# A change to a kernel

A Trainium2 kernel in raw Bass. Each change is traced through the code before it is run; then its result is given, and at the end why.

## The inputs

From the reference program:

~~~python
kernel_name = 'mk_adaln_d1_jaxref_r4_f33fa8'
_drawn_inputs = setup_inputs
def setup_inputs(seed: int=0):
    np.random.seed(seed)
    _w = jnp.asarray
    def _L0_attn_setup():
        import jax, jax.numpy as jnp
        import numpy as np
        B, T, C, H = (4, 1024, 512, 16)
        Dh = C // H
        def _feature_map(x):
            return jax.nn.elu(x) + 1.0
        key = jax.random.key(seed)
        ks = jax.random.split(key, 7)
        s = 0.02
        return {'x': jax.random.normal(ks[0], (B, T, C), dtype=jnp.float32), 'cos': jax.random.uniform(ks[1], (T, Dh), dtype=jnp.float32), 'sin': jax.random.uniform(ks[2], (T, Dh), dtype=jnp.float32), 'Wq': jax.random.normal(ks[3], (C, C), dtype=jnp.float32) * s, 'Wk': jax.random.normal(ks[4], (C, C), dtype=jnp.float32) * s, 'Wv': jax.random.normal(ks[5], (C, C), dtype=jnp.float32) * s, 'Wo': jax.random.normal(ks[6], (C, C), dtype=jnp.float32) * s}
    _L0_attn_in = _L0_attn_setup()
    def _L0_ffn_setup():
        import jax, jax.numpy as jnp
        import numpy as np
        IN_F, OUT_F = (512, 512)
        N_EXPERTS, RANK, TOP_K = (8, 128, 2)
        key = jax.random.key(seed)
        k_x, k_r, k_a, k_b = jax.random.split(key, 4)
        hidden_states = jax.random.normal(k_x, (4, 1024, IN_F), dtype=jnp.float32)
        router_w = jax.random.normal(k_r, (IN_F, N_EXPERTS), dtype=jnp.float32) * IN_F ** (-0.5)
        Wa = jax.random.normal(k_a, (N_EXPERTS, IN_F, RANK), dtype=jnp.float32) * IN_F ** (-0.5)
        Wb = jax.random.normal(k_b, (N_EXPERTS, RANK, OUT_F), dtype=jnp.float32) * RANK ** (-0.5)
        return {'hidden_states': hidden_states, 'router_w': router_w, 'Wa': Wa, 'Wb': Wb}
    _L0_ffn_in = _L0_ffn_setup()
    _L0_c = _w((lambda *s: np.random.randn(*s).astype(np.float32) * 0.05)(2, 512))
    _L0_wmod = _w((lambda *s: np.random.randn(*s).astype(np.float32) * 0.05)(512, 6 * 512) * 512 ** (-0.5))
    _d = {'L0_attn_x': _L0_attn_in['x'], 'L0_attn_cos': _L0_attn_in['cos'], 'L0_attn_sin': _L0_attn_in['sin'], 'L0_attn_Wq': _L0_attn_in['Wq'], 'L0_attn_Wk': _L0_attn_in['Wk'], 'L0_attn_Wv': _L0_attn_in['Wv'], 'L0_attn_Wo': _L0_attn_in['Wo'], 'L0_ffn_router_w': _L0_ffn_in['router_w'], 'L0_ffn_Wa': _L0_ffn_in['Wa'], 'L0_ffn_Wb': _L0_ffn_in['Wb'], 'L0_c': _L0_c, 'L0_wmod': _L0_wmod}
    _x0 = _d['L0_attn_x']
    _d['L0_attn_x'] = jax.random.normal(jax.random.fold_in(jax.random.key(seed), 1), (2, 1024, 512), dtype=_x0.dtype)
    del _x0
    return _d
def setup_inputs(seed=0):
    import zlib
    import numpy as np
    out = dict(_drawn_inputs(seed))
    spreads = {}
    factors = {'L0_attn_Wq': 8.0, 'L0_attn_Wk': 8.0, 'L0_attn_Wv': 6.904, 'L0_attn_Wo': 7.57}
    for name, (base, spread) in spreads.items():
        noise = np.random.default_rng([zlib.crc32(name.encode()), seed]).standard_normal(out[name].shape)
        drawn = base * np.exp(spread * noise) if base else spread * noise
        out[name] = jnp.asarray(drawn.astype(out[name].dtype))
    for name, factor in factors.items():
        out[name] = (out[name] * factor).astype(out[name].dtype)
    return out
~~~

## The kernel

This version passes the check below. Parts that the changes do not touch are left out, as marked.

~~~python
from contextlib import ExitStack
import concourse.bass as bass
from concourse import mybir
ALU = mybir.AluOpType
ACT = mybir.ActivationFunctionType
AX = mybir.AxisListType
F32 = mybir.dt.float32
F32R = mybir.dt.float32r
U32 = mybir.dt.uint32
P = 128
LN_EPS = 1e-5
DEN_EPS = 1e-6
# ... lines 13 to 15 left out
CA, SA, SB, CB, GA, GB = range(6)
IN_WMOD = [1, 0, 3, 4, 2, 5]
Q, K, V = range(3)
def adaln_block(nc, x, c_cols, wq, wk, wv, wo, router, wa, wb, wmod, out):
    TOK, C = x.shape
    B = c_cols.shape[2]
    E, R, _ = wb.shape
    KC = C // P
    NT = TOK // P
    TB = NT // B
# ... lines 26 to 35 left out
    ROW = C * 4
    WQKV_AT = BASE
    WO_AT = WQKV_AT + 2 * 3 * KC * ROW
    XQ_AT = WO_AT + KC * ROW
    U_AT = XQ_AT + NT * ROW
    WA_AT = U_AT + 2 * B * KC * ROW
    MODS_AT = WA_AT + 2 * KC * NB * ROW
    STAGE_AT = MODS_AT + 6 * B * ROW
    SMALL_AT = STAGE_AT + 13 * ROW
    def at(name, shape, dt, offset):
# ... lines 46 to 52 stand in the diff
    BLOCKS = 2 * TG + E - 1
# ... lines 54 to 66 stand in the diff
    y_blk = block_row("y_blk", YBLK, C)
    part_0 = at("part_0", [P, TG, C], F32, U_AT)
    part_1 = at("part_1", [P, TG, C], F32, U_AT + TG * ROW)
    assert block_end[0] <= XQ_AT
    wo_f = at("wo_f", [P, KC, C], F32, WO_AT)
    xq = at("xq", [P, NT, C], F32, XQ_AT)
    m_hi = at("m_hi", [P, B, KC, C], F32R, U_AT)
# ... lines 74 to 81 stand in the diff
    def stage(name, n, dt=F32, rows=1, shape=None):
        return at(name, shape or [P, rows * C], dt, STAGE_AT + n * ROW)
# ... lines 84 to 97 left out
    TAB_AT = STAGE_AT + 7 * ROW
    ex_le = at("ex_le", [P, BLOCKS, E], F32, TAB_AT)
    ex_start = at("ex_start", [P, BLOCKS, E], F32, TAB_AT + 768)
    ex_own = at("ex_own", [P, BLOCKS, E], F32, TAB_AT + 2 * 768)
# ... lines 102 to 105 left out
    def small(name, shape, dt=F32):
        n = 1
        for d in shape[1:]:
            n *= d
        t = at(name, shape, dt, small_end[0])
        small_end[0] += -(-n * 4 // 32) * 32
        return t
    ident = small("ident", [P, P])
# ... lines 114 to 122 left out
    expert_no = small("expert_no", [P, E])
# ... lines 124 to 128 left out
    mean_var_2 = small("mean_var_2", [P, 2])
    var_eps_2 = small("var_eps_2", [P, 1])
    rstd_2 = small("rstd_2", [P, 1])
# ... lines 132 to 134 left out
    sq_sum = small("sq_sum", [P, 1])
# ... lines 136 to 142 left out
    ratio = small("ratio", [P, 1])
    ratio_1 = small("ratio_1", [P, 1])
    before_it = small("before_it", [P, P])
    counting = small("counting", [P, 32], U32)
    count_f = small("count_f", [P, 32])
    steps_128 = small("steps_128", [P, E])
    row_no = small("row_no", [P, 1])
# ... lines 150 to 156 stand in the diff
    picked = small("picked", [P, 2, E])
    slot = small("slot", [P, ROWS, 2], U32)
    slot_f = small("slot_f", [P, 2])
    ex_count = small("ex_count", [P, E])
    ex_blocks = small("ex_blocks", [P, E])
    ex_end = small("ex_end", [P, E])
    blk_expert_f = small("blk_expert_f", [P, BLOCKS])
# ... lines 164 to 176 stand in the diff
        banks = [ctx.enter_context(nc.psum_tensor(f"bank{n}", [P, C], F32)) for n in range(8)]
# ... lines 178 to 182 left out
        misc_ps, t_ps, attn_ps = banks[5], banks[6], banks[7]
        xT_ps, y_ps, up_ps = banks[0], banks[1], banks[2]
        logit_ps, pos_ps, total_ps = misc_ps[:, 0:E], misc_ps[:, 16:16 + E], misc_ps[:, 32:32 + E]
        def sem(name):
            return ctx.enter_context(nc.semaphore(name))
        c_in, wo_in, router_in, wa_in, wb_in = (sem(s) for s in ("c_in", "wo_in", "router_in", "wa_in", "wb_in"))
# ... lines 189 to 212 left out
        sq_ready, sq_floored, norm_ready = sem("sq_ready"), sem("sq_floored"), sem("norm_ready")
        h2_scaled, h2_ready, h2_transposed, h2T_ready = (sem(s) for s in ("h2_scaled", "h2_ready", "h2_transposed", "h2T_ready"))
        logit_mm, logits_ready, top2_step, gap_ready, ratio_ready = (
            sem(s) for s in ("logit_mm", "logits_ready", "top2_step", "gap_ready", "ratio_ready"))
# ... lines 217 to 237 stand in the diff
            if not (isinstance(value, int) and value <= 0):
# ... lines 239 to 243 left out
        def cols(j, width=P):
# ... lines 245 to 256 stand in the diff
        def in_all(eng, sems, upto, each=16):
            for r, s in enumerate(sems):
                n = len(range(r, upto, len(sems)))
                if n:
                    eng.wait_ge(s, each * n)
        def part_of(j, lag):
            t = (j - PARTS_FROM - lag) // 2
            return t if (j - PARTS_FROM - lag) % 2 == 0 and 0 <= t < TG else None
# ... lines 265 to 269 left out
        def _(sp):
# ... lines 271 to 287 left out
            for n in (CB, GA, GB):
                load_wmod(n).then_inc(wmod_in, 16)
            load_wo(0)
# ... lines 291 to 300 stand in the diff
                sp.wait_ge(qz_ready, n + 1)
                wait(sp, x1_ready, n - 1)
                sp.dma_start(xq[:, n, :], x_t[:, n, :]).then_inc(x_again[n % 2], 16)
# ... lines 304 to 351 stand in the diff
                if part_of(j, 7) is not None:
# ... lines 353 to 364 left out
        def _(pool):
            nc.gpsimd.memset(ident[:], 1.0).then_inc(const_step, 1)
            pool.wait_ge(const_step, 1)
            nc.gpsimd.affine_select(out=ident[:], in_=ident[:], compare_op=ALU.is_equal, fill=0.0, base=0,
                                    pattern=[[-1, P]], channel_multiplier=1).then_inc(ident_ready, 1)
            pool.wait_ge(ident_ready, 1)
            pool.wait_ge(const_ready, CONSTANTS)
            def routing_constants():
# ... lines 373 to 392 stand in the diff
                wait_apart(pool, pool_passed, h_ready, m)
                nc.gpsimd.tensor_scalar(var_eps[:], mean_var[:, 1:2], LN_EPS, None, ALU.add).then_inc(var_ready, 1)
# ... lines 395 to 438 left out
            def inverse_norm(n):
                pool.wait_ge(sq_ready, n + 1)
                wait_apart(pool, pool_passed, logits_ready, n)
                nc.gpsimd.tensor_scalar(sq_floor[:], sq_sum[:], NORM_FLOOR * NORM_FLOOR, None, ALU.max).then_inc(sq_floored, 1)
# ... lines 443 to 469 stand in the diff
                a, b, c = SLOT_BATCHES.get(i, NO_SLOTS)
# ... lines 471 to 475 left out
                if i and i % TG == 0:
# ... lines 477 to 498 stand in the diff
            act.wait_ge(c_in, 16)
            nc.scalar.activation(exp_c[:], c_sb[:], ACT.Exp, scale=-1.0).then_inc(c_exp, 1)
# ... lines 501 to 558 left out
            def sum_k_out(b):
# ... lines 560 to 570 stand in the diff
                    nc.scalar.activation(m_hi[:, b, j, :], m_ps[b][j][:], ACT.Copy).then_inc(m_hi_ready, 1)
# ... lines 572 to 574 left out
            act.wait_ge(wmod_in, 16 * 3)
# ... lines 576 to 584 stand in the diff
            phi_parts_k(TB)
# ... lines 586 to 590 left out
            def copy_h2T(n):
                act.wait_ge(h2_transposed, n + 1)
                wait(act, logit_mm, n)
                nc.scalar.activation(h2T[:], t_ps[:], ACT.Copy).then_inc(h2T_ready, 1)
# ... lines 595 to 606 stand in the diff
            def copy_xT(s):
                act.wait_ge(xT_mm, s + 1)
                wait(act, up_mm, s - 1)
                nc.scalar.activation(xT_blk[:, s % 2, :], xT_ps[:], ACT.Copy).then_inc(xT_ready, 1)
            def copy_up(s):
# ... lines 612 to 625 stand in the diff
                    act.wait_ge(x1_ready, NT)
                for half, dst in ((0, part_0), (1, part_1)):
# ... lines 628 to 643 stand in the diff
                if t == NT - 1:
# ... lines 645 to 677 stand in the diff
                    load_parts(part_of(j, 0))
            in_all(act, blk_out, NBLK)
            act.wait_ge(out_ready, TG)
# ... lines 681 to 683 left out
        def _(dve):
# ... lines 685 to 856 left out
            def add_attention(n):
                dve.wait_ge(attn_mm, n + 1)
                dve.wait_ge(x_again[n % 2], rounds(n, 2))
                nc.vector.tensor_tensor(xq[:, n, :], xq[:, n, :], attn_ps[:], ALU.add).then_inc(x1_ready, 1)
                dve.wait_ge(x1_ready, n + 1)
# ... lines 862 to 873 stand in the diff
                dve.wait_ge(logit_mm, n + 1)
                dve.wait_ge(norm_ready, n + 1)
                nc.vector.tensor_scalar(logits[:], logit_ps, inv_norm[:, 0:1], None, ALU.mult).then_inc(logits_ready, 1)
                dve.wait_ge(logits_ready, n + 1)
                nc.vector.max(out=top[:], in_=logits[:]).then_inc(top2_step, 1)
                dve.wait_ge(top2_step, base + 1)
                nc.vector.max_index(top_at[:], top[:], logits[:]).then_inc(top2_step, 1)
                nc.vector.tensor_tensor(gap[:], top[:, 1:2], top[:, 0:1], ALU.subtract).then_inc(gap_ready, 1)
                dve.wait_ge(top2_step, base + 2)
                nc.vector.tensor_copy(top_at_f[:], top_at[:, 0:2]).then_inc(top2_step, 1)
                dve.wait_ge(top2_step, base + 3)
                nc.vector.tensor_tensor(own[:], expert_no[:].unsqueeze(1).broadcast_to((P, 2, E)),
                                        top_at_f[:].unsqueeze(2).broadcast_to((P, 2, E)), ALU.is_equal).then_inc(own_ready, 1)
# ... lines 887 to 900 stand in the diff
                nc.vector.tensor_tensor(picked[:], own[:], pos_ps.unsqueeze(1).broadcast_to((P, 2, E)),
                                        ALU.mult).then_inc(picked_ready, 1)
                nc.vector.tensor_tensor(cum[:], cum[:], own_sum[:], ALU.add).then_inc(cum_ready, 1)
                dve.wait_ge(picked_ready, n + 1)
                nc.vector.tensor_reduce(slot_f[:], picked[:], AX.X, ALU.add).then_inc(slot_summed, 1)
                dve.wait_ge(slot_summed, n + 1)
                nc.vector.tensor_copy(slot[:, n % ROWS, :], slot_f[:]).then_inc(slot_ready, 1)
            def make_tables(g):
# ... lines 909 to 926 left out
                nc.vector.tensor_reduce(blk_expert_f[:], ex_le[:], AX.X, ALU.add).then_inc(table_step, 1)
                nc.vector.tensor_tensor(ex_start[:], ex_end[:].unsqueeze(1).broadcast_to(blocks), ex_le[:],
# ... lines 929 to 989 stand in the diff
                    statistics(t + 1, xq[:, t + 1, :])
# ... lines 991 to 1004 stand in the diff
                    modulate(t + 1, xq[:, t + 1, :], mods[:, CA, 1, :], mods[:, SA, 1, :])
# ... lines 1006 to 1028 stand in the diff
            rest_of_hT(TB + 1)
            rest_of_qz(0)
# ... lines 1031 to 1044 stand in the diff
            finish(TG - 1)
            for n in range(TG, NT):
                finish_last(n)
        @block.tensor
        def _(pe):
# ... lines 1050 to 1183 left out
            def transpose_h2(n):
                pe.wait_ge(h2_ready, n + 1)
# ... lines 1186 to 1192 stand in the diff
                wait(pe, picked_ready, n)
                if n % TG == 0 and n:
                    pe.wait_ge(table_step, TABLE * (n // TG - 1) + 1)
                for k in range(KC):
                    last = mm(logit_ps, h2T[:, cols(k)], router_raw[:, k, :], start=(k == 0), stop=(k == KC - 1))
                last.then_inc(logit_mm, 1)
            def positions(n):
                pe.wait_ge(own_ready, 2 * n + 2)
                if n + n // TG:
                    pe.wait_ge(cum_ready, n + n // TG)
                mm(pos_ps, before_it[:], own_sum[:], start=True, stop=False)
                mm(pos_ps, ones[:], cum[:], start=False, stop=True).then_inc(pos_mm, 1)
# ... lines 1205 to 1208 left out
            def transpose_block(s):
                pe.wait_ge(blk_in[s % XBLK], rounds(s, XBLK))
                wait(pe, xT_ready, s)
                for k in range(KC):
# ... lines 1213 to 1222 stand in the diff
                    last = mm(up_ps[:, cols(0)], wa_blk[:, s % WBLK, cols(k)], xT_blk[:, s % 2, cols(k)],
# ... lines 1224 to 1234 left out
            def block_slot(s):
                if s % BLOCKS == 0:
                    pe.wait_ge(tables_ready, s // BLOCKS + 1)
                    transpose_block(s)
                if (s + 1) % BLOCKS:
                    transpose_block(s + 1)
                block_up(s)
                if s % BLOCKS:
                    block_down(s - 1, expert.pop(s - 1))
                expert[s] = expert_of(s)
            def step(i):
                a, b, c = SLOT_BATCHES.get(i, NO_SLOTS)
                t = i + TB + 1
                if t < NT:
# ... lines 1249 to 1267 stand in the diff
                    times_v(t)
                    if t + 1 < NT:
                        transpose_h(t + 1)
# ... lines 1271 to 1284 stand in the diff
            transpose_h(TB + 1)
# ... lines 1286 to 1326 left out
~~~

## The check

Each version is built for the chip and then run in the instruction-level simulator with its race detector on. The run must end, and the outputs must be finite and agree with the reference within bounds. A version can fail by a data race, a semaphore race, a deadlock, NaN or inf, wrong values, a read of memory that it has not written, or a refusal by the build. The simulator fills memory that was never written with NaN and refuses most reads of bytes that still belong to an earlier tile.

## Change 1, to the kernel above

~~~diff
--- before.py
+++ after.py
@@ -46,7 +46,7 @@
         return nc.alloc_sbuf_tensor_at(name, shape, dt, offset=offset)
     w_hi = at("w_hi", [P, 3, KC, C], F32R, WQKV_AT)
     w_lo = at("w_lo", [P, 3, KC, C], F32R, WQKV_AT + 3 * KC * ROW)
-    ROWLEN = C + 2
+    META = 4
     G = 2
     TG = NT // G
     CAP = TG * P
@@ -54,13 +54,14 @@
     NBLK = G * BLOCKS
     wb_f = at("wb_f", [P, E * C], F32, WQKV_AT)
     BLOCK_AT = WQKV_AT + E * ROW
-    XBLK, WBLK, YBLK = 5, 3, 3
+    XBLK, WBLK, YBLK, MBLK = 5, 3, 3, 6
     block_end = [BLOCK_AT]
     def block_row(name, n, width, dt=F32):
         t = at(name, [P, n, width], dt, block_end[0])
         block_end[0] += -(-n * width * 4 // 32) * 32
         return t
-    x_blk = block_row("x_blk", XBLK, ROWLEN)
+    x_blk = block_row("x_blk", XBLK, C)
+    meta_blk = block_row("meta_blk", NBLK, META)
     wa_blk = block_row("wa_blk", WBLK, KC * R)
     xT_blk = block_row("xT_blk", 2, C)
     upT_blk = block_row("upT_blk", 2, P)
@@ -74,8 +75,10 @@
     m_lo = at("m_lo", [P, B, KC, C], F32R, U_AT + B * KC * ROW)
     wa_f = at("wa_f", [P, KC, E * R], F32, WA_AT + KC * NB * ROW)
     ROWS = 3
-    rows = at("rows", [P, ROWS, 2, ROWLEN], F32, WA_AT)
-    h2T = at("h2T", [P, C], F32, WA_AT + 2 * ROWS * ROWLEN * 4 + 16)
+    rows = at("rows", [P, ROWS, C], F32, WA_AT)
+    h2T = at("h2T", [P, C], F32, WA_AT + ROWS * ROW)
+    t_sq = at("t_sq", [P, C], F32, WA_AT + (ROWS + 2) * ROW)
+    no_rows = at("no_rows", [P, G * (E + 1) * CAP // P, META], U32, WA_AT + (ROWS + 3) * ROW)
     wmod_raw = at("wmod_raw", [P, 6, KC, C], F32, U_AT)
     raw = at("w_raw", [P, 3, KC, C], F32, WQKV_AT + 3 * KC * ROW)
     mods = at("mods", [P, 6, B, C], F32, MODS_AT)
@@ -150,7 +153,8 @@
     base_u = small("base_u", [P, G * E], U32)
     base_row = small("base_row", [P, G, E])
     cum_init = small("cum_init", [P, G, E])
-    token_no = small("token_no", [P, 2, NT], U32)
+    token_no = small("token_no", [P, 2, NT, 2], U32)
+    meta = small("meta", [P, ROWS, 2, META])
     own = small("own", [P, 2, E])
     own_sum = small("own_sum", [P, E])
     cum = small("cum", [P, E])
@@ -164,13 +168,11 @@
     blk_first = small("blk_first", [P, BLOCKS])
     blk_off = small("blk_off", [P, BLOCKS])
     blk_row_f = small("blk_row_f", [P, BLOCKS])
-    blk_left = small("blk_left", [P, BLOCKS])
     blk_expert = small("blk_expert", [P, NBLK], U32)
     blk_row = small("blk_row", [P, NBLK], U32)
-    blk_mask = small("blk_mask", [P, NBLK], U32)
-    blk_to = small("blk_to", [P, NBLK], U32)
-    slots = nc.dram_tensor("slots", [G * E * CAP, ROWLEN], F32, kind="Internal").ap()
-    wa_by = nc.dram_tensor("wa_by", [E * P, KC * R], F32, kind="Internal").ap()
+    slots = nc.dram_tensor("slots", [G * (E + 1) * CAP, META], F32, kind="Internal").ap()
+    h_rows = [nc.dram_tensor(f"h_rows{g}", [TG * P, C], F32, kind="Internal").ap() for g in range(G)]
+    h_rows_t = [t.rearrange("(n p) c -> p n c", p=P) for t in h_rows]
     parts = nc.dram_tensor("parts", [2 * TOK, C], F32, kind="Internal").ap()
     parts_t = parts.rearrange("(n p) c -> p n c", p=P)
     with ExitStack() as ctx:
@@ -217,21 +219,23 @@
         own_ready, pos_mm, picked_ready, slot_ready, cum_ready = (
             sem(s) for s in ("own_ready", "pos_mm", "picked_ready", "slot_ready", "cum_ready"))
         slot_summed = sem("slot_summed")
-        weight_step, row_ends_ready, row_copied = sem("weight_step"), sem("row_ends_ready"), sem("row_copied")
-        filled = [sem(f"filled{g}") for g in range(G)]
+        weight_step, meta_ready = sem("weight_step"), sem("meta_ready")
+        filled = sem("filled")
+        h_stored = [sem(f"h_stored{n}") for n in range(ROWS)]
         scattered = [sem(f"scattered{n}") for n in range(ROWS)]
         route_step, route_consts = sem("route_step"), sem("route_consts")
-        total_mm, table_step, tables_left, tables_ready = (sem(s) for s in ("total_mm", "table_step", "tables_left", "tables_ready"))
+        total_mm, table_step, blk_row_ready, tables_ready = (
+            sem(s) for s in ("total_mm", "table_step", "blk_row_ready", "tables_ready"))
+        meta_in = [sem(f"meta_in{n}") for n in range(MBLK)]
         blk_in = [sem(f"blk_in{n}") for n in range(XBLK)]
         blk_out = [sem(f"blk_out{n}") for n in range(YBLK)]
         wa_copied = sem("wa_copied")
-        wa_sorted, wa_blk_in = sem("wa_sorted"), [sem(f"wa_blk_in{n}") for n in range(WBLK)]
         xT_mm, xT_ready, up_mm, up_ready = (sem(s) for s in ("xT_mm", "xT_ready", "up_mm", "up_ready"))
-        y_mm, y_ready, to_ready = (sem(s) for s in ("y_mm", "y_ready", "to_ready"))
+        y_mm, y_ready = sem("y_mm"), sem("y_ready")
         part_in = [sem(f"part_in{n}") for n in range(TG)]
         last_in = [[sem(f"last_in{n}_{half}") for half in range(2)] for n in range(TG // 2)]
         half_added = sem("half_added")
-        parts_added, parts_gated, out_ready = sem("parts_added"), sem("parts_gated"), sem("out_ready")
+        out_ready = sem("out_ready")
         sp_passed, pool_passed, dve_passed, act_passed, pe_passed = (
             sem(s) for s in ("sp_passed", "pool_passed", "dve_passed", "act_passed", "pe_passed"))
         def wait(eng, s, value):
@@ -245,12 +249,12 @@
             return slice(j * width, (j + 1) * width)
         def f32(t):
             return t.bitcast(F32)
-        ROUTE_CONSTS = 10
+        ROUTE_CONSTS = 9
         CONSTANTS = 7 + P // DH + E
-        TABLE = 15
-        SLOT_BATCHES = {9: (None, 0, 1), 10: (2, 3, 4), 11: (5, 6, 7), 12: (8, 9, 10), 13: (11, 12, 13), 14: (14, 15, 16),
-                        15: (17, 18, 19), 16: (20, 21, 22)}
-        NO_SLOTS = (None, None, None)
+        TABLE = 11
+        SLOT_BATCHES = {9: ((), (0,), (1,)), 10: ((2,), (3,), (4,)), 11: ((5,), (6,), (7,)), 12: ((8,), (9,), (10,)),
+                        13: ((11,), (12,), (13,)), 14: ((14,), (15,), (16,)), 15: ((17,), (18,), ()), 16: ((19,), (20, 21), (22,))}
+        NO_SLOTS = ((), (), ())
         PARTS_FROM = 4
         def rounds(s, n):
             return 16 * (s // n + 1)
@@ -291,10 +295,8 @@
             sp.dma_start(router_raw[:], router).then_inc(router_in, 16)
             sp.dma_start(wa_f[:], chunked(wa)).then_inc(wa_in, 16)
             sp.dma_start(xq[:, TB:NT, :], x_t[:, TB:NT, :]).then_inc(x_in[3], 16)
-            sp.wait_ge(wa_in, 16)
-            for k in range(KC):
-                sp.dma_start(wa_by.rearrange("(e p) (k r) -> p e k r", p=P, r=R)[:, :, k, :],
-                             wa_f[:, k, :].rearrange("p (e r) -> p e r", r=R)).then_inc(wa_sorted, 16)
+            sp.wait_ge(route_consts, ROUTE_CONSTS)
+            sp.dma_start(slots.rearrange("(p r) c -> p r c", p=P).bitcast(U32), no_rows[:]).then_inc(filled, 16)
             sp.wait_ge(m_mm, KC)
             load_wo(1)
             def reload_x(n):
@@ -304,48 +306,34 @@
             def store(n):
                 sp.wait_ge(out_ready, n + 1)
                 sp.dma_start(out_t[:, n, :], xq[:, n, :]).then_inc(out_done, 16)
-            def load_block(s):
+            def load_meta(s):
                 if s % BLOCKS == 0:
                     g = s // BLOCKS
                     sp.wait_ge(tables_ready, g + 1)
                     in_all(sp, scattered, TG * (g + 1), 32)
-                if s >= XBLK:
-                    sp.wait_ge(xT_mm, s - XBLK + 1)
-                    sp.wait_ge(to_ready, s - XBLK + 1)
-                    sp.wait_ge(y_ready, s - XBLK + 1)
-                first = sp.value_load(blk_row[0:1, s:s + 1], min_val=0, max_val=G * E * CAP - P)
-                sp.dma_start(x_blk[:, s % XBLK, :], slots[bass.ds(first, P), :]).then_inc(blk_in[s % XBLK], 16)
-            def load_wa(s):
-                if s == 0:
-                    sp.wait_ge(wa_sorted, 16 * KC)
-                if s >= WBLK:
-                    sp.wait_ge(up_mm, s - WBLK + 1)
-                e = sp.value_load(blk_expert[0:1, s:s + 1], min_val=0, max_val=E - 1)
-                sp.dma_start(wa_blk[:, s % WBLK, :], wa_by[bass.ds(e * P, P), :]).then_inc(wa_blk_in[s % WBLK], 16)
+                if s >= MBLK:
+                    sp.wait_ge(xT_mm, s - MBLK + 1)
+                first = sp.value_load(blk_row[0:1, s:s + 1], min_val=0, max_val=G * (E + 1) * CAP - P)
+                sp.dma_start(meta_blk[:, s, :], slots[bass.ds(first, P), :]).then_inc(meta_in[s % MBLK], 16)
             def load_ahead(s):
                 g = s // BLOCKS
                 if s % BLOCKS == 0:
-                    for t in range(3):
-                        load_block(s + t)
-                        if g == 0 and t < 2:
-                            load_wa(s + t)
-                if (s + 3) // BLOCKS == g:
-                    load_block(s + 3)
-                if g == 0 and (s + 2) // BLOCKS == g:
-                    load_wa(s + 2)
+                    for t in range(MBLK - 1):
+                        load_meta(s + t)
+                if (s + MBLK - 1) // BLOCKS == g:
+                    load_meta(s + MBLK - 1)
             for n in range(TB):
                 reload_x(n)
             sp.wait_ge(q_mm, NT)
             sp.dma_start(wb_f[:].rearrange("p (e c) -> p e c", c=C), wb.rearrange("e r c -> r e c")).then_inc(wb_in, 16)
             for i in range(TB - 1, NT + 1):
                 a, b, c = SLOT_BATCHES.get(i, NO_SLOTS)
-                if a is not None:
-                    load_ahead(a)
+                for s in a:
+                    load_ahead(s)
                 if i + 1 < NT:
                     reload_x(i + 1)
-                for s in (b, c):
-                    if s is not None:
-                        load_ahead(s)
+                for s in b + c:
+                    load_ahead(s)
             stored = 0
             for j in range(BLOCKS):
                 load_ahead(BLOCKS + j)
@@ -373,20 +361,23 @@
                 nc.gpsimd.affine_select(out=before_it[:], in_=ones[:], compare_op=ALU.is_gt, fill=0.0, base=0,
                                         pattern=[[1, P]], channel_multiplier=-1).then_inc(route_consts, 1)
                 nc.gpsimd.iota(counting[:], pattern=[[1, 32]], base=0, channel_multiplier=0).then_inc(route_step, 1)
-                nc.gpsimd.iota(base_u[:], pattern=[[CAP, G * E]], base=0, channel_multiplier=0).then_inc(route_step, 1)
-                nc.gpsimd.iota(token_no[:].rearrange("p k n -> p (k n)"), pattern=[[P, 2 * NT]], base=0,
+                nc.gpsimd.iota(base_u[:].rearrange("p (g e) -> p g e", e=E), pattern=[[(E + 1) * CAP, G], [CAP, E]], base=0, channel_multiplier=0).then_inc(route_step, 1)
+                nc.gpsimd.iota(token_no[:, 0, :, :], pattern=[[P, NT], [TOK, 2]], base=0,
                                channel_multiplier=1).then_inc(route_consts, 1)
+                nc.gpsimd.iota(token_no[:, 1, :, :].rearrange("p (g t) k -> p g t k", g=G), pattern=[[0, G], [P, TG], [0, 2]], base=0,
+                               channel_multiplier=1).then_inc(route_consts, 1)
+                nc.gpsimd.memset(no_rows[:], 0).then_inc(route_step, 1)
+                nc.gpsimd.memset(meta[:], 0.0).then_inc(route_consts, 1)
                 nc.gpsimd.memset(cum_init[:], 0.0).then_inc(route_step, 1)
-                nc.gpsimd.memset(blk_to[:], 2 * TOK).then_inc(route_consts, 1)
-                pool.wait_ge(route_step, 3)
+                pool.wait_ge(route_step, 4)
+                nc.gpsimd.memset(no_rows[:, :, 0:1], 2 * TOK).then_inc(route_consts, 1)
                 nc.gpsimd.tensor_copy(count_f[:], counting[:]).then_inc(route_consts, 1)
                 nc.gpsimd.tensor_copy(base_row[:].rearrange("p g e -> p (g e)"), base_u[:]).then_inc(route_consts, 1)
                 nc.gpsimd.tensor_copy(cum_init[0:1, :, :].rearrange("p g e -> p (g e)"), base_u[0:1, :]).then_inc(route_consts, 1)
-                pool.wait_ge(route_consts, 6)
-                nc.gpsimd.tensor_scalar(steps_128[:], count_f[:, 0:E], float(P), None, ALU.mult).then_inc(route_consts, 1)
-                nc.gpsimd.tensor_copy(row_no[:], token_no[:, 0, 0:1]).then_inc(route_consts, 1)
-                nc.gpsimd.tensor_copy(cum[:], cum_init[:, 0, :]).then_inc(route_consts, 1)
                 pool.wait_ge(route_consts, ROUTE_CONSTS - 1)
+                nc.gpsimd.tensor_scalar(steps_128[:], count_f[:, 0:E], float(P), None, ALU.mult).then_inc(route_step, 1)
+                nc.gpsimd.tensor_copy(cum[:], cum_init[:, 0, :]).then_inc(route_step, 1)
+                pool.wait_ge(route_step, 6)
                 pool.sem_inc(route_consts, 1)
             def inverse_std(m):
                 pool.wait_ge(stats_ready, m + 1)
@@ -443,27 +434,36 @@
                 pool.wait_ge(sq_floored, n + 1)
                 nc.gpsimd.tensor_tensor(inv_norm[:], sq_floor[:], minus_half[:], ALU.pow).then_inc(norm_ready, 1)
             def scatter_rows(n):
-                if n % TG == 0:
-                    pool.wait_ge(filled[n // TG], 16)
+                if n == 0:
+                    pool.wait_ge(filled, 16)
                 pool.wait_ge(slot_ready, n + 1)
-                pool.wait_ge(row_ends_ready, n + 1)
+                pool.wait_ge(meta_ready, n + 1)
                 for k in range(2):
-                    if k == 1:
-                        pool.wait_ge(row_copied, n + 1)
                     nc.gpsimd.indirect_dma_start(
                         out=slots[:, :], out_offset=bass.IndirectOffsetOnAxis(ap=slot[:, n % ROWS, k:k + 1], axis=0),
-                        in_=rows[:, n % ROWS, k, :], in_offset=None).then_inc(scattered[n % ROWS], 16)
+                        in_=meta[:, n % ROWS, k, :], in_offset=None).then_inc(scattered[n % ROWS], 16)
+            def gather_block(s):
+                if s % BLOCKS == 0:
+                    in_all(pool, h_stored, TG * (s // BLOCKS + 1))
+                pool.wait_ge(meta_in[s % MBLK], rounds(s, MBLK))
+                if s >= XBLK:
+                    pool.wait_ge(xT_mm, s - XBLK + 1)
+                nc.gpsimd.indirect_dma_start(
+                    out=x_blk[:, s % XBLK, :], out_offset=None, in_=h_rows[s // BLOCKS][:, :],
+                    in_offset=bass.IndirectOffsetOnAxis(ap=meta_blk[:, s, 1:2].bitcast(U32), axis=0)).then_inc(
+                        blk_in[s % XBLK], 16)
             def scatter_block(s):
                 pool.wait_ge(y_ready, s + 1)
-                pool.wait_ge(to_ready, s + 1)
                 nc.gpsimd.indirect_dma_start(
-                    out=parts[:, :], out_offset=bass.IndirectOffsetOnAxis(ap=blk_to[:, s:s + 1], axis=0),
+                    out=parts[:, :], out_offset=bass.IndirectOffsetOnAxis(ap=meta_blk[:, s, 0:1].bitcast(U32), axis=0),
                     in_=y_blk[:, s % YBLK, :], in_offset=None, bounds_check=2 * TOK - 1,
                     oob_is_err=False).then_inc(blk_out[s % YBLK], 16)
-            def add_parts(n):
-                pool.wait_ge(part_in[n], 32)
-                nc.gpsimd.tensor_tensor(part_0[:, n, :], part_0[:, n, :], part_1[:, n, :], ALU.add).then_inc(parts_added, 1)
             def block_slot(s):
+                if s % BLOCKS == 0:
+                    for t in range(3):
+                        gather_block(s + t)
+                if (s + 3) // BLOCKS == s // BLOCKS:
+                    gather_block(s + 3)
                 if s % BLOCKS:
                     scatter_block(s - 1)
             def step(i):
@@ -477,22 +477,19 @@
                     scatter_rows(i - 1)
                 if i < NT:
                     inverse_std_2(i)
-                for s in (a, b):
-                    if s is not None:
-                        block_slot(s)
+                for s in a + b:
+                    block_slot(s)
                 if i < NT:
                     inverse_norm(i)
                 if i >= 1 and i % TG:
                     scatter_rows(i - 1)
-                if c is not None:
-                    block_slot(c)
+                for s in c:
+                    block_slot(s)
             for i in range(NT + 1):
                 step(i)
             scatter_block(BLOCKS - 1)
             for j in range(BLOCKS):
                 block_slot(BLOCKS + j)
-                if part_of(j, 3) is not None:
-                    add_parts(part_of(j, 3))
             scatter_block(NBLK - 1)
         @block.scalar
         def _(act):
@@ -560,11 +557,6 @@
                 act.wait_ge(ksum_mm, b + 1)
                 act.wait_ge(h_ready, (b + 1) * TB)
                 nc.scalar.activation(mods[:, CA, b, :], ksum_ps[b][:], ACT.Copy).then_inc(ksum_ready, 1)
-            def fill_slots(g):
-                fill = 4
-                act.dma_start(slots[g * E * CAP:(g + 1) * E * CAP, :].rearrange("(p m r) c -> p m (r c)", p=P, r=fill),
-                              wa_f[:].rearrange("p k n -> p (k n)")[:, 0:fill * ROWLEN].unsqueeze(1).broadcast_to(
-                                  (P, E * CAP // P // fill, fill * ROWLEN))).then_inc(filled[g], 16)
             def split_m(b):
                 for j in range(KC):
                     act.wait_ge(m_mm, b * KC + j + 1)
@@ -576,9 +568,6 @@
             with act.Fori(2, 5) as t:
                 tile(t, t, d=B * t)
             tile(GA + 1, GA + 1)
-            act.wait_ge(wa_in, 16)
-            for g in range(G):
-                fill_slots(g)
             for i in (TB - 2, TB - 1):
                 tile(i)
             sum_k_out(0)
@@ -595,12 +584,9 @@
             def square_sum(n):
                 act.wait_ge(h2_ready, n + 1)
                 wait(act, norm_ready, n)
-                if n >= ROWS:
-                    act.wait_ge(scattered[n % ROWS], 32 * (n // ROWS))
-                nc.scalar.activation(rows[:, n % ROWS, 1, 0:C], rows[:, n % ROWS, 0, 0:C], ACT.Square, accum_out=sq_sum[:]).then_inc(sq_ready, 1)
-            def copy_row(n):
-                act.wait_ge(sq_ready, n + 1)
-                nc.scalar.activation(rows[:, n % ROWS, 1, 0:C], rows[:, n % ROWS, 0, 0:C], ACT.Copy).then_inc(row_copied, 1)
+                nc.scalar.activation(t_sq[:], rows[:, n % ROWS, :], ACT.Square, accum_out=sq_sum[:]).then_inc(sq_ready, 1)
+            def store_rows(n):
+                act.dma_start(h_rows_t[n // TG][:, n % TG, :], rows[:, n % ROWS, :]).then_inc(h_stored[n % ROWS], 16)
             def exp_gap(n):
                 act.wait_ge(gap_ready, n + 1)
                 nc.scalar.activation(ratio[:], gap[:], ACT.Exp).then_inc(ratio_ready, 1)
@@ -612,14 +598,14 @@
                 act.wait_ge(up_mm, s + 1)
                 wait(act, y_mm, s - 1)
                 nc.scalar.activation(upT_blk[:, s % 2, :], up_ps[:, cols(0)], ACT.Copy).then_inc(up_ready, 1)
-            def weigh_y(s):
-                if s >= BLOCKS:
-                    return
-                act.wait_ge(y_mm, s + 1)
-                if s >= YBLK:
-                    act.wait_ge(blk_out[s % YBLK], 16 * (s // YBLK))
-                nc.scalar.activation(y_blk[:, s % YBLK, :], y_ps[:], ACT.Copy,
-                                     scale=x_blk[:, s % XBLK, C + 1:C + 2]).then_inc(y_ready, 1)
+            def copy_wa(s):
+                if s >= WBLK:
+                    act.wait_ge(up_mm, s - WBLK + 1)
+                if s % BLOCKS == 0:
+                    act.wait_ge(tables_ready, s // BLOCKS + 1)
+                e = act.value_load(blk_expert[0:1, s:s + 1], min_val=0, max_val=E - 1)
+                nc.scalar.activation(wa_blk[:, s % WBLK, :].rearrange("p (k r) -> p k r", r=R),
+                                     wa_f[:, :, bass.ds(e * R, R)], ACT.Copy).then_inc(wa_copied, 1)
             def load_parts(n):
                 if n == 0:
                     in_all(act, blk_out, BLOCKS)
@@ -628,16 +614,19 @@
                     act.dma_start(dst[:, n, :], parts_t[:, half * NT + n, :]).then_inc(part_in[n], 16)
             def block_slot(s):
                 if s % BLOCKS == 0:
+                    copy_wa(s)
+                    copy_wa(s + 1)
                     copy_xT(s)
                 if (s + 1) % BLOCKS:
                     copy_xT(s + 1)
                 copy_up(s)
-                if s % BLOCKS:
-                    weigh_y(s - 1)
+                if (s + 2) // BLOCKS == s // BLOCKS:
+                    copy_wa(s + 2)
             def step(i):
                 a, b, c = SLOT_BATCHES.get(i, NO_SLOTS)
                 t = i + TB + 1
-                if i >= 1:
+                early = i % TG == 0
+                if i >= 1 and early:
                     exp_gap(i - 1)
                 if t < NT:
                     phi_parts_k(t)
@@ -645,33 +634,33 @@
                     sum_k_out(1)
                 if i + 1 < NT:
                     split_qz(i + 1)
-                if a is not None:
-                    block_slot(a)
+                if i >= 1 and not early:
+                    exp_gap(i - 1)
+                for s in a:
+                    block_slot(s)
                 if t < NT:
                     copy_v(t)
                 if i == TB - 1:
                     split_m(1)
-                if b is not None:
-                    block_slot(b)
+                for s in b:
+                    block_slot(s)
                 if i < NT:
                     square_sum(i)
+                    store_rows(i)
                 if t + 1 < NT:
                     split_hT(t + 1, (q_mm, t + 1))
                 if i < NT:
                     copy_h2T(i)
                 if t < NT:
                     phi_parts_q(t)
-                if i < NT:
-                    copy_row(i)
-                if c is not None:
-                    block_slot(c)
+                for s in c:
+                    block_slot(s)
             copy_v(TB)
             split_hT(TB + 1, (q_mm, TB + 1))
             split_qz(0)
             phi_parts_q(TB)
             for i in range(NT + 1):
                 step(i)
-            weigh_y(BLOCKS - 1)
             for j in range(BLOCKS):
                 block_slot(BLOCKS + j)
                 if part_of(j, 0) is not None:
@@ -862,12 +851,12 @@
             def modulate_2(n):
                 b = n // TB
                 if n >= ROWS:
-                    dve.wait_ge(scattered[n % ROWS], 32 * (n // ROWS))
-                nc.vector.scalar_tensor_tensor(out=rows[:, n % ROWS, 0, 0:C], in0=xq[:, n, :], scalar=mean_var_2[:, 0:1],
+                    dve.wait_ge(h_stored[n % ROWS], 16 * (n // ROWS))
+                nc.vector.scalar_tensor_tensor(out=rows[:, n % ROWS, :], in0=xq[:, n, :], scalar=mean_var_2[:, 0:1],
                                                in1=mods[:, CB, b, :], op0=ALU.subtract, op1=ALU.mult).then_inc(h2_scaled, 1)
                 dve.wait_ge(h2_scaled, n + 1)
                 dve.wait_ge(rstd2_ready, n + 1)
-                nc.vector.scalar_tensor_tensor(out=rows[:, n % ROWS, 0, 0:C], in0=rows[:, n % ROWS, 0, 0:C], scalar=rstd_2[:, 0:1],
+                nc.vector.scalar_tensor_tensor(out=rows[:, n % ROWS, :], in0=rows[:, n % ROWS, :], scalar=rstd_2[:, 0:1],
                                                in1=mods[:, SB, b, :], op0=ALU.mult, op1=ALU.add).then_inc(h2_ready, 1)
             def choose(n):
                 base = 3 * n
@@ -887,14 +876,16 @@
                 dve.wait_ge(own_ready, 2 * n + 1)
                 nc.vector.tensor_tensor(own_sum[:], own[:, 0, :], own[:, 1, :], ALU.add).then_inc(own_ready, 1)
             def end_rows(n):
+                if n >= ROWS:
+                    dve.wait_ge(scattered[n % ROWS], 32 * (n // ROWS))
                 dve.wait_ge(ratio_ready, n + 1)
                 nc.vector.tensor_scalar(ratio_1[:], ratio[:], 1.0, None, ALU.add).then_inc(weight_step, 1)
-                nc.vector.tensor_copy(rows[:, n % ROWS, :, C:C + 1].bitcast(U32), token_no[:, :, n:n + 1])
+                nc.vector.tensor_copy(meta[:, n % ROWS, :, 0:2].bitcast(U32), token_no[:, :, n, :].rearrange("p j k -> p k j"))
                 dve.wait_ge(weight_step, 2 * n + 1)
-                nc.vector.reciprocal(rows[:, n % ROWS, 0, C + 1:C + 2], ratio_1[:]).then_inc(weight_step, 1)
+                nc.vector.reciprocal(meta[:, n % ROWS, 0, 2:3], ratio_1[:]).then_inc(weight_step, 1)
                 dve.wait_ge(weight_step, 2 * n + 2)
-                nc.vector.tensor_tensor(rows[:, n % ROWS, 1, C + 1:C + 2], ratio[:], rows[:, n % ROWS, 0, C + 1:C + 2],
-                                        ALU.mult).then_inc(row_ends_ready, 1)
+                nc.vector.tensor_tensor(meta[:, n % ROWS, 1, 2:3], ratio[:], meta[:, n % ROWS, 0, 2:3],
+                                        ALU.mult).then_inc(meta_ready, 1)
             def find_slots(n):
                 g = n // TG
                 dve.wait_ge(pos_mm, n + 1)
@@ -929,61 +920,47 @@
                                         ALU.mult).then_inc(table_step, 1)
                 dve.wait_ge(table_step, first + 7)
                 nc.vector.tensor_reduce(blk_first[:], ex_start[:], AX.X, ALU.max).then_inc(table_step, 1)
-                nc.vector.tensor_tensor(ex_own[:], blk_expert_f[:].unsqueeze(2).broadcast_to(blocks),
-                                        expert_no[:].unsqueeze(1).broadcast_to(blocks), ALU.is_equal).then_inc(table_step, 1)
-                dve.wait_ge(table_step, first + 9)
+                dve.wait_ge(table_step, first + 8)
                 nc.vector.tensor_tensor(blk_off[:], count_f[:, 0:BLOCKS], blk_first[:], ALU.subtract).then_inc(table_step, 1)
-                nc.vector.tensor_tensor(ex_own[:], ex_own[:], ex_count[:].unsqueeze(1).broadcast_to(blocks),
-                                        ALU.mult).then_inc(table_step, 1)
-                nc.vector.tensor_scalar(blk_expert_f[:], blk_expert_f[:], float(E - 1), None, ALU.min).then_inc(table_step, 1)
-                dve.wait_ge(table_step, first + 12)
+                nc.vector.tensor_scalar(blk_expert[:, here], blk_expert_f[:], float(E - 1), None, ALU.min).then_inc(table_step, 1)
+                dve.wait_ge(table_step, first + 10)
                 nc.vector.tensor_scalar(blk_off[:], blk_off[:], float(P), float(CAP - P), ALU.mult, ALU.min).then_inc(table_step, 1)
-                nc.vector.tensor_reduce(blk_left[:], ex_own[:], AX.X, ALU.add).then_inc(table_step, 1)
-                nc.vector.tensor_copy(blk_expert[:, here], blk_expert_f[:])
-                dve.wait_ge(table_step, first + 14)
+                dve.wait_ge(table_step, first + 11)
                 nc.vector.scalar_tensor_tensor(out=blk_row_f[:], in0=blk_expert_f[:], scalar=float(CAP), in1=blk_off[:],
-                                               op0=ALU.mult, op1=ALU.add).then_inc(table_step, 1)
-                nc.vector.tensor_tensor(blk_left[:], blk_left[:], blk_off[:], ALU.subtract).then_inc(tables_left, 1)
-                dve.wait_ge(table_step, first + TABLE)
-                dve.wait_ge(tables_left, g + 1)
-                nc.vector.tensor_scalar(blk_mask[:, here], blk_left[:], row_no[:, 0:1], None, ALU.is_gt)
-                nc.vector.tensor_scalar(blk_row[:, here], blk_row_f[:], float(g * E * CAP), None, ALU.add).then_inc(tables_ready, 1)
-            def find_rows_to(s):
-                dve.wait_ge(blk_in[s % XBLK], rounds(s, XBLK))
-                dve.wait_ge(tables_ready, s // BLOCKS + 1)
-                nc.vector.copy_predicated(blk_to[:, s:s + 1], blk_mask[:, s:s + 1],
-                                          x_blk[:, s % XBLK, C:C + 1].bitcast(U32)).then_inc(to_ready, 1)
-            def copy_wa(s):
-                if s >= WBLK:
-                    dve.wait_ge(up_mm, s - WBLK + 1)
-                dve.wait_ge(tables_ready, s // BLOCKS + 1)
-                e = dve.value_load(blk_expert[0:1, s:s + 1], min_val=0, max_val=E - 1)
-                nc.vector.tensor_copy(wa_blk[:, s % WBLK, :].rearrange("p (k r) -> p k r", r=R),
-                                      wa_f[:, :, bass.ds(e * R, R)]).then_inc(wa_copied, 1)
+                                               op0=ALU.mult, op1=ALU.add).then_inc(blk_row_ready, 1)
+                dve.wait_ge(blk_row_ready, g + 1)
+                nc.vector.tensor_scalar(blk_row[:, here], blk_row_f[:], float(g * (E + 1) * CAP), None, ALU.add).then_inc(tables_ready, 1)
             def gate_y(s):
                 dve.wait_ge(y_mm, s + 1)
-                dve.wait_ge(blk_out[s % YBLK], 16 * (s // YBLK))
+                if s >= YBLK:
+                    dve.wait_ge(blk_out[s % YBLK], 16 * (s // YBLK))
                 nc.vector.scalar_tensor_tensor(out=y_blk[:, s % YBLK, :], in0=y_ps[:],
-                                               scalar=x_blk[:, s % XBLK, C + 1:C + 2], in1=mods[:, GB, 1, :],
+                                               scalar=meta_blk[:, s, 2:3], in1=mods[:, GB, s // BLOCKS, :],
                                                op0=ALU.mult, op1=ALU.mult).then_inc(y_ready, 1)
+            def block_slot(s):
+                if s % BLOCKS:
+                    gate_y(s - 1)
             def finish(n):
-                dve.wait_ge(parts_added, n + 1)
-                nc.vector.tensor_tensor(part_0[:, n, :], part_0[:, n, :], mods[:, GB, n // TB, :],
-                                        ALU.mult).then_inc(parts_gated, 1)
-                dve.wait_ge(parts_gated, n + 1)
-                nc.vector.tensor_tensor(xq[:, n, :], xq[:, n, :], part_0[:, n, :], ALU.add).then_inc(out_ready, 1)
+                dve.wait_ge(part_in[n], 32)
+                nc.vector.tensor_tensor(xq[:, n, :], xq[:, n, :], part_0[:, n, :], ALU.add).then_inc(half_added, 1)
+                dve.wait_ge(half_added, n + 1)
+                nc.vector.tensor_tensor(xq[:, n, :], xq[:, n, :], part_1[:, n, :], ALU.add).then_inc(out_ready, 1)
             def finish_last(n):
                 t = n - TG
                 dve.wait_ge(last_in[t // 2][0], 16)
                 nc.vector.tensor_tensor(xq[:, n, :], xq[:, n, :], part_0[:, t, :], ALU.add).then_inc(half_added, 1)
                 dve.wait_ge(last_in[t // 2][1], 16)
-                dve.wait_ge(half_added, t + 1)
+                dve.wait_ge(half_added, n + 1)
                 nc.vector.tensor_tensor(xq[:, n, :], xq[:, n, :], part_1[:, t, :], ALU.add).then_inc(out_ready, 1)
             def step(i):
                 a, b, c = SLOT_BATCHES.get(i, NO_SLOTS)
                 t = i + TB + 1
-                if i >= 1:
+                early = i % TG == 0
+                if i >= 1 and early:
                     choose(i - 1)
+                    end_rows(i - 1)
+                    find_slots(i - 1)
+                    make_tables(i // TG - 1)
                 if t <= NT:
                     phi_q(t - 1)
                 if t + 1 < NT:
@@ -991,14 +968,10 @@
                 if i + 1 == TB:
                     mask_kv(1)
                     dve.wait_ge(ksum_ready, B)
-                if i and i % TG == 0:
-                    end_rows(i - 1)
-                    find_slots(i - 1)
-                    make_tables(i // TG - 1)
                 if i + 1 < NT:
                     normalise_q(i + 1)
-                if a is not None:
-                    find_rows_to(a)
+                if i >= 1 and not early:
+                    choose(i - 1)
                 if t < NT:
                     phi_k(t)
                 if t + 1 < NT:
@@ -1006,23 +979,25 @@
                 if i < NT:
                     add_attention(i)
                     statistics_2(i)
-                if b is not None:
-                    find_rows_to(b)
                 if i + 1 < NT:
                     rest_of_qz(i + 1)
                 if i < NT:
                     modulate_2(i)
-                if i >= 1 and i % TG:
+                for s in a:
+                    block_slot(s)
+                if i >= 1 and not early:
                     end_rows(i - 1)
                     find_slots(i - 1)
+                for s in b:
+                    block_slot(s)
                 if t == NT - 2:
                     gate_wo(1)
                 if i == TB - 1:
                     rest_of_m(1)
                 if t + 1 < NT:
                     rest_of_hT(t + 1)
-                if c is not None:
-                    find_rows_to(c)
+                for s in c:
+                    block_slot(s)
             dve.wait_ge(ksum_ready, 1)
             dve.wait_ge(wo_gated, 1)
             normalise_q(0)
@@ -1031,14 +1006,9 @@
             dve.wait_ge(route_consts, ROUTE_CONSTS)
             for i in range(NT + 1):
                 step(i)
-            for s in range(BLOCKS, BLOCKS + 2):
-                copy_wa(s)
+            gate_y(BLOCKS - 1)
             for j in range(BLOCKS):
-                find_rows_to(BLOCKS + j)
-                if j + 2 < BLOCKS:
-                    copy_wa(BLOCKS + j + 2)
-                if j:
-                    gate_y(BLOCKS + j - 1)
+                block_slot(BLOCKS + j)
                 if part_of(j, 5) is not None:
                     finish(part_of(j, 5))
             gate_y(NBLK - 1)
@@ -1186,7 +1156,7 @@
                 wait(pe, h2T_ready, n)
                 pe.wait_ge(qzT_lo_ready, min(n + 2, NT))
                 for k in range(KC):
-                    last = nc.tensor.transpose(t_ps[:, cols(k)], rows[:, n % ROWS, 0, cols(k)], ident[:])
+                    last = nc.tensor.transpose(t_ps[:, cols(k)], rows[:, n % ROWS, cols(k)], ident[:])
                 last.then_inc(h2_transposed, 1)
             def route(n):
                 pe.wait_ge(h2T_ready, n + 1)
@@ -1213,10 +1183,7 @@
                     last = nc.tensor.transpose(xT_ps[:, cols(k)], x_blk[:, s % XBLK, cols(k)], ident[:])
                 last.then_inc(xT_mm, 1)
             def block_up(s):
-                if s < BLOCKS:
-                    pe.wait_ge(wa_blk_in[s % WBLK], rounds(s, WBLK))
-                else:
-                    pe.wait_ge(wa_copied, s - BLOCKS + 1)
+                pe.wait_ge(wa_copied, s + 1)
                 pe.wait_ge(xT_ready, s + 1)
                 wait(pe, up_ready, s)
                 for k in range(KC):
@@ -1249,19 +1216,19 @@
                     times_k(t)
                 if t == NT - 1:
                     sum_k(1)
-                early = t < NT or i % TG == 0
+                early = i % TG == 0
                 if i >= 1 and early:
                     positions(i - 1)
                 if i < NT:
                     attention(i)
-                if i >= 1 and not early:
-                    positions(i - 1)
-                if i and i < NT and i % TG == 0:
+                if i and i < NT and early:
                     totals(i // TG - 1)
                 if i + 1 < NT:
                     transpose_qz(i + 1)
-                if a is not None:
-                    block_slot(a)
+                if i >= 1 and not early:
+                    positions(i - 1)
+                for s in a:
+                    block_slot(s)
                 if i == NT:
                     totals(i // TG - 1)
                 if t < NT:
@@ -1271,14 +1238,14 @@
                     times_q(t)
                 if i == TB - 1:
                     make_m(1)
-                if b is not None:
-                    block_slot(b)
+                for s in b:
+                    block_slot(s)
                 if i < NT:
                     transpose_h2(i)
                 if t < NT:
                     add_kv(t, t - TB)
-                if c is not None:
-                    block_slot(c)
+                for s in c:
+                    block_slot(s)
                 if i < NT:
                     route(i)
             times_v(TB)
~~~

### Trace

1. Inventory, in diff order.
- Layout: ROWLEN goes, META = 4. `x_blk` narrows to C. New: `meta_blk` (46 rows of 16 B), `rows` with one copy, moved `h2T`, `t_sq`, `no_rows`, `meta`, a 4-D `token_no`.
- DRAM: `slots` becomes 18432 x 4. `h_rows0` and `h_rows1` appear, `wa_by` goes.
- Semaphores: `meta_ready`, one `filled`, `h_stored`, `meta_in` and `blk_row_ready` come. `to_ready`, `row_copied`, `wa_sorted`, `wa_blk_in` and the parts pair go. ROUTE_CONSTS = 9, TABLE = 11.
- SP: the wait on `wa_in` and the `wa_by` copies go. One fill DMA and `load_meta` come.
- Pool: new constants, scatter from `meta`, `gather_block`; `add_parts` goes.
- ACT: `fill_slots` goes with its `act.wait_ge(wa_in, 16)`. `store_rows` and `copy_wa` come; `weigh_y` goes.
- DVE: shorter tables, `gate_y` for all blocks, `finish` with two adds, new step order. PE: `wa_copied` for all blocks, `positions` moved.

2. Sizes. B=2, NT=16, TB=8, TG=8, E=8, CAP=1024, BLOCKS=23, ROW=2048 B. E*R = 1024 makes NB=2, so `wa_f` begins at WA_AT + 8 rows. `rows` takes rows 0-2, `h2T` row 3, `t_sq` row 5. `no_rows` is 144*4*4 = 2304 B from row 6 and ends below row 8. Block buffers end near 8 + 13.5 rows + 736 B, under `wo_f` at 24 rows.

3. Does `no_rows` meet `wmod_raw`? That array covers U_AT rows 0-23, the last 8 of which are WA rows 0-7, so its entry 5 shares the bytes of `no_rows`. The memset sits in `routing_constants`, whose call is in lines left out. No verdict can rest on it.

4. Constants. `route_step`: counting, base_u, no_rows, cum_init = 4, which meets `wait_ge(route_step, 4)`. `route_consts`: before_it, two iotas, meta, the no_rows column, count_f, base_row, cum_init = 8 = ROUTE_CONSTS - 1. Two more steps give 6, and the sem_inc makes 9. The counts agree.

5. Contents. `token_no[:,0,n,k]` = p + 128n + 2048k, the row of `parts`. `token_no[:,1,n,k]` = p + 128(n mod 8), the row of `h_rows[g]`. The DVE copy to `meta[...,0:2]` permutes j and k to match, and all values are below 2^24. Unfilled slots hold 4096, dropped by `bounds_check=2 * TOK - 1`, and gather row 0, a legal row.

6. Tables. After step 7: blk_first 8, blk_off 9, blk_expert 10, blk_off 11, equal to TABLE. An unused block keeps expert 8 in `blk_expert_f`, so its row is at most 9216 + 8192 + 896 = 18304 = 18432 - 128. `blk_expert` is clamped to 7 for the weight load. Both are in bounds.

7. Could `modulate_2(n)` overwrite `rows` too early? `h_stored` covers the DMA read: n=3 waits 16, n=6 waits 32. The ACT square and PE transpose of n-3 are not covered by that wait. `choose(n-1)` ran earlier on DVE after `norm_ready` and `logit_mm`, which follow `sq_ready` and `h2_transposed`. All three readers are ordered.

8. `meta` and `slot` reuse: `end_rows(n)` waits `scattered` 32*(n//3) before both are rewritten. `t_sq` reuse: `wait(act, norm_ready, n)` follows the previous square's completion.

9. Gather. For g=0 the `h_stored` counts are 48, 48, 32. The store of n=8 adds to `h_stored[2]` only after `modulate_2(8)` saw 32, so no partial mixture meets the wait. Group 1 stores go to another DRAM tensor. `meta_in[s % 6]`: `load_meta(6)` waits `xT_mm` 1, which follows gather 0 and hence its `meta_in` wait. `x_blk` reuse waits `xT_mm` s-4. `meta_blk` is never reused, so `gate_y` and the scatter read stable bytes.

10. Deadlock at step 10? Pool does `block_slot(2)`: gather(5) needs `xT_mm` 1, then scatter(1) needs `y_ready` 2. DVE reaches `gate_y(1)` after `modulate_2(10)`, whose rstd comes from Pool's `inverse_std_2(10)`, issued before the slot. PE issues attention(10), transpose_qz(11), positions(9), then slot 2. At i=16 DVE's `make_tables(1)` precedes its slots; PE's slot 19 does down(18), needing `gate_y(17)`, done at step 15, and then issues totals(1). No visible cycle is found.

11. `copy_wa(s)` on ACT. Slot reuse: s=3 waits `up_mm` 1, s=23 waits 21. PE waits `wa_copied` s+1, and `blk_expert` is covered by `tables_ready`. The other input is `wa_f[:, :, bass.ds(e * R, R)]`. Who orders its load? The writer is `sp.dma_start(wa_f[:], chunked(wa)).then_inc(wa_in, 16)`.

12. Removed blocks and their waits: SP's `wait_ge(wa_in, 16)` and ACT's `wait_ge(wa_in, 16)`. The old DVE copy inherited the order through the fill, `filled`, the scatters and SP's `blk_in`. Now the fill reads `no_rows`, after `route_consts` only. `copy_wa(0)` waits `tables_ready` 1, which descends from routing and never from `wa_in`. No printed line waits on `wa_in`. A wait in omitted ACT, DVE or PE lines could exist, but both printed ones are gone.

13. Does queue order help? Later SP DMAs (`x_in[3]`, `filled`) have waiters. The Trainium skill's DMA page says two DMAs on one queue are not ordered by it and that the author's ordering is the completion semaphore. It also says the increment is strongly ordered per engine, and all three DMAs appear to span 128 partitions, so the chip would probably deliver the bytes. Whether the race detector credits that is not stated. Values would very likely be right, since the load is issued long before step 9.

14. End: `finish` raises `half_added` to 8 and `finish_last` waits n+1 = 9..16; the counts match. `mods[:, GB, s // BLOCKS, :]` picks the batch, since a group is a batch here.

15. Weighing: tables, slots and counts close. The fault that stands is the DMA write of `wa_f` against ACT's read in `copy_wa(0)`, with the `wa_in` waits removed. The `no_rows` overlap with `wmod_raw` is a second possible race. The forecast is a data race report, tempered by omitted lines and by the detector possibly accepting queue order.

Verdict before the run: it fails with a data race (chance of passing: 42 in 100).

### Result

The version passed the check. It also gave the right result on a Trainium2 chip.

## Why change 1 passed

A near version failed with a data race:

~~~text
RaceCondition: Single-core race (core 0)
READ(cum_init_138) without proper synchronization with prior op WRITE(cum_init_138) which is Pool instruction #56, but this READ is only synchronized with Pool instructions through #55.
Prior Instruction I-1067 :  PL TensorCopy out=[dt.float32@cum_init_138_set:[[16, 1], [1, 16]]] in=[dt.uint32@base_u_136_set:[[16, 1], [1, 16]]]  update:S[route_consts]++1
Current Instruction I-1070 :  PL TensorCopy out=[dt.float32@cum_143_set:[[8, 128], [1, 8]]] in=[dt.float32@cum_init_138_set:[[16, 128], [1, 8]]]  update:S[route_step]++1
~~~

From that version to this one (the hunks that bear on the fault; 6 others are left out):

~~~diff
--- before.py
+++ after.py
@@ -250,5 +250,5 @@
         def f32(t):
             return t.bitcast(F32)
-        ROUTE_CONSTS = 8
+        ROUTE_CONSTS = 9
         CONSTANTS = 7 + P // DH + E
         TABLE = 11
@@ -362,8 +362,9 @@
                                         pattern=[[1, P]], channel_multiplier=-1).then_inc(route_consts, 1)
                 nc.gpsimd.iota(counting[:], pattern=[[1, 32]], base=0, channel_multiplier=0).then_inc(route_step, 1)
-                nc.gpsimd.iota(base_u[:], pattern=[[CAP, G * E]], base=0, channel_multiplier=0).then_inc(route_step, 1)
-                for j, step in ((0, TOK), (1, 0)):
-                    nc.gpsimd.iota(token_no[:, j, :, :], pattern=[[P, NT], [step, 2]], base=0,
-                                   channel_multiplier=1).then_inc(route_consts, 1)
+                nc.gpsimd.iota(base_u[:].rearrange("p (g e) -> p g e", e=E), pattern=[[(E + 1) * CAP, G], [CAP, E]], base=0, channel_multiplier=0).then_inc(route_step, 1)
+                nc.gpsimd.iota(token_no[:, 0, :, :], pattern=[[P, NT], [TOK, 2]], base=0,
+                               channel_multiplier=1).then_inc(route_consts, 1)
+                nc.gpsimd.iota(token_no[:, 1, :, :].rearrange("p (g t) k -> p g t k", g=G), pattern=[[0, G], [P, TG], [0, 2]], base=0,
+                               channel_multiplier=1).then_inc(route_consts, 1)
                 nc.gpsimd.memset(no_rows[:], 0).then_inc(route_step, 1)
                 nc.gpsimd.memset(meta[:], 0.0).then_inc(route_consts, 1)
~~~

The constant setup on Pool could most easily have broken. `route_consts` is incremented by `before_it`, the two `token_no` iotas, `meta`, the `no_rows` column, `count_f`, `base_row` and `cum_init`: 8 increments. With `ROUTE_CONSTS = 9`, `pool.wait_ge(route_consts, ROUTE_CONSTS - 1)` asks for all 8 before `cum` is copied from `cum_init`.

The near version had the same 8 increments but `ROUTE_CONSTS = 8`, so it waited for 7. The last, I-1067 writing `cum_init`, stayed uncovered. The message says so: I-1070 is synchronized only through Pool #55, while the write is #56. The rule is from the message: a Pool read needs to be synchronized with Pool instructions through the producing Pool instruction, as by a wait or an explicit drain.

The removed `wa_in` waits appear to be covered through `filled`. SP issues the `wa_f` load before the fill, and Pool waits for `filled` 16 before scattering. `end_rows(7)` waits `scattered` before `make_tables(0)`, and `copy_wa(0)` waits `tables_ready`. By the Trainium skill's DMA page, each engine's increment lands after its earlier writes, and 128 partitions use all 16 engines. That the checker accepts this same chain is likely, not shown.

The trace in hindsight. Step 12 stopped short: "the fill reads `no_rows`, after `route_consts` only" looks at the fill's inputs. It skips what its completion likely proves about the earlier `wa_f` load, if both run on the same 16 engines. It also says `tables_ready` descends "from routing" without following `end_rows(n)`, whose `dve.wait_ge(scattered[n % ROWS], 32 * (n // ROWS))` leads back to `pool.wait_ge(filled, 16)`.

Step 13 cited the strongly ordered increment and the 128 partitions. It concluded only that the chip would probably deliver the bytes, left the detector open, and never joined `filled` to `copy_wa(0)`. Step 15 ranked this as the standing fault; the passing version has these lines and ran clean.

Step 3 left the `no_rows` and `wmod_raw` overlap open, and step 15 still counted it as a possible race; the pass reported none. Step 4's count of 8 and its sum of 9 were right, and they close the risk that the near version shows.

To carry over. When a change adds or removes increments before a counted wait on Pool, recount them against the constant. When it removes a DMA wait, trace each consumer back through later completions on the same queue that cover all 16 engines before calling the load unordered.
